# A change to a kernel

A Trainium2 kernel in raw Bass. Each change is traced through the code before it is run; then its result is given, and at the end why.

## The inputs

From the reference program:

~~~python
kernel_name = 'mk_metaformer_d2_conv_nchw256_r2_ea43e9'
~~~

The reference program's inputs, by name, type and shape:

~~~text
x: float32 [8, 128, 64, 64]
L0_conv_w1: float32 [32, 128]
L0_conv_b1: float32 [32]
L0_conv_bn_gamma: float32 [32]
L0_conv_bn_beta: float32 [32]
L0_conv_bn_mean: float32 [32]
L0_conv_bn_var: float32 [32]
L0_conv_w2: float32 [196, 32]
L0_conv_b2: float32 [196]
L0_ffn_gate_w: float32 [128, 8]
L0_ffn_gate_b: float32 [8]
L0_ffn_w1: float32 [8, 128, 512]
L0_ffn_b1: float32 [8, 512]
L0_ffn_w2: float32 [8, 512, 128]
L0_ffn_b2: float32 [8, 128]
L1_conv_weight: float32 [128, 128, 3, 3]
L1_conv_bias: float32 [128]
L1_ffn_W_gat: float32 [128, 16]
L1_ffn_att_src: float32 [4, 4]
L1_ffn_att_dst: float32 [4, 4]
L1_ffn_b_gat: float32 [16]
L1_ffn_ln_gamma: float32 [16]
L1_ffn_ln_beta: float32 [16]
L1_ffn_W1: float32 [4, 128, 256]
L1_ffn_b1: float32 [4, 256]
L1_ffn_W2: float32 [4, 256, 128]
L1_ffn_b2: float32 [4, 128]
L1_ffn_edge_index: int32 [2, 524288]
~~~

## The kernel

This version passes the check below. Parts that the changes do not touch are left out, as marked.

~~~python
from contextlib import ExitStack
import numpy as np
import concourse.bass as bass
from concourse import mybir
ALU = mybir.AluOpType
ACT = mybir.ActivationFunctionType
AX = mybir.AxisListType
F32 = mybir.dt.float32
BF16 = mybir.dt.bfloat16
I32 = mybir.dt.int32
P = 128
B, H, W = 8, 64, 64
HW = H * W
M = B * HW
TILES = HW // P
# ... lines 16 to 19 left out
GC = P // G
OUT = 5
IN = OUT + KS - 1
# ... lines 23 to 31 left out
FE = NEDGE // P
# ... lines 33 to 86 left out
def involution_and_routing(nc, scattered, x, x1, xb, yb, keep, edges, keys, sign, pick, ident, w):
    gates_all = keep
    with ExitStack() as ctx:
        sb = lambda n, s, d: ctx.enter_context(nc.sbuf_tensor(f"a_{n}", s, d))
# ... lines 91 to 94 left out
        bank = [ctx.enter_context(nc.psum_tensor(f"a_bank{i}", [P, NT], F32)) for i in range(8)]
# ... lines 96 to 125 left out
        lg, ex, eq, oh, cum, pos = (shared[:, n * TILES * E0:(n + 1) * TILES * E0].rearrange(
# ... lines 127 to 130 left out
        mx, se, prb, ix, pt, kept, sl = [T1(n) for n in ("mx", "se", "prb", "ix", "pt", "kept", "sl")]
# ... lines 132 to 169 left out
        chain = sem("chain")
# ... lines 171 to 198 left out
        def _(sp):
            sp.dma_start(xr[:], x[0]).then_inc(raw_loaded, 16)
            for dst, src in ((w1t[:], w["w1t"]), (w2t[0:CR].rearrange("k g t -> k (g t)"), w["w2t"]),
# ... lines 202 to 204 left out
                sp.dma_start(dst, src).then_inc(consts, 16)
# ... lines 206 to 227 left out
        def _(pool):
# ... lines 229 to 252 left out
            def patches(i, a):
                if a >= 2:
                    pool.wait_ge(patch_psum, NX4 * i + (PR * (a - 1) - 1) // 4 + 1)
                rows = xp[:, OUT * a:OUT * a + IN]
                nc.gpsimd.tensor_copy(
                    xq[a % 2].rearrange("p (b r c) -> p b r c", r=IN, c=IN),
                    bass.AP(tensor=rows.tensor, offset=rows.offset,
                            ap=[list(rows.ap[0]), [OUT, PR], [PI, IN], [1, IN]])).then_inc(patch_rows, 1)
            def scatter(i):
# ... lines 262 to 268 left out
                pool.sem_inc(ht_free, 1)
# ... lines 270 to 396 left out
        def _(act):
# ... lines 398 to 408 left out
            def exp(i):
                act.wait_ge(shifted, i + 1)
                nc.scalar.activation(ex[:], lg[:], ACT.Exp).then_inc(exps, 1)
# ... lines 412 to 418 left out
            def sums(i, v):
                a, (b0, b1) = v // 3, cols[v % 3]
                act.wait_ge(sum_psum, NS * i + (v + 1))
                for g in range(G):
                    src = bank[6 + v % 2][GC * g:GC * (g + 1), 0:(b1 - b0) * G * NOUT].rearrange(
                        "p (b g r c) -> p b g r c", g=G, r=OUT, c=OUT)[:, :, g]
                    dst = so[GC * g:GC * (g + 1), OUT * a:OUT * (a + 1), OUT * b0:OUT * b1].rearrange(
                        "p r (b c) -> p b r c", c=OUT)
                    last = nc.scalar.copy(dst, src)
                last.then_inc(sum_act, 1)
# ... lines 429 to 432 left out
            for key, from_ in zip(keys, (edges[1], edges[0])):
                act.dma_start(key[:].bitcast(I32), from_).then_inc(keys_loaded, 16)
# ... lines 435 to 476 left out
        def _(dve):
# ... lines 478 to 496 left out
            nc.vector.tensor_tensor(bn[:, 6:7], bn[:, 0:1], bn[:, 3:4], ALU.subtract).then_inc(bn_chain, 1)
# ... lines 498 to 517 left out
            K = 23
            def routing(i):
                n = [0]
                def link(ins):
                    n[0] += 1
                    ins.then_inc(chain, 1)
                    dve.wait_ge(chain, K * i + n[0])
# ... lines 525 to 532 left out
                nc.vector.tensor_tensor(lg[:], lg[:], by_token(mx), ALU.subtract).then_inc(shifted, 1)
# ... lines 534 to 547 left out
                for e in range(E0):
                    last = nc.vector.tensor_tensor_scan(cum[:, :, e], ex[:, :, e], ex[:, :, e],
# ... lines 550 to 618 left out
def experts(nc, y_stored, xb, yb, v, keys, sign, ident, w):
# ... lines 620 to 622 left out
    with ExitStack() as ctx:
        sb = lambda n, s, d=F32: ctx.enter_context(nc.sbuf_tensor(f"b_{n}", s, d))
# ... lines 625 to 628 left out
        bank = [ctx.enter_context(nc.psum_tensor(f"b_bank{i}", [P, NT], F32)) for i in range(8)]
# ... lines 630 to 787 left out
        def _(dve):
            state = {"stage": 0, "turns": 0}
            def sort_step(z):
# ... lines 791 to 794 left out
                if NETWORK[z][0] == "turn":
                    dve.sem_inc(turn_in, 1)
# ... lines 797 to 800 left out
            for n in range(SLABS):
# ... lines 802 to 813 left out
                nc.vector.tensor_tensor(y[:, n % 2], bank[5 + n % 2][:].rearrange("p (k d) -> p k d", d=P),
                                        b2[:, s].unsqueeze(1).broadcast_to([P, 4, P]), ALU.add).then_inc(y_ready, 1)
# ... lines 816 to 820 left out
NH, NE = 4, 4
HF = NH * NE
ROW = HF + NH
N = M
RES = HF + 2 * NH
BIG = 1e30
# ... lines 827 to 829 left out
def combine_conv_sort(nc, x1, yb, x3, hn, rows, adst, v, ends, endtab, keep, pick, ident, w, edges, buf, sign, begun):
# ... lines 831 to 837 left out
    with ExitStack() as ctx:
        sb = lambda n, s, d=F32: ctx.enter_context(nc.sbuf_tensor(f"c_{n}", s, d))
# ... lines 840 to 843 left out
        ps = lambda n: ctx.enter_context(nc.psum_tensor(f"c_{n}", [P, NT], F32))
# ... lines 845 to 887 left out
        iotas, coded_ready, hot_ready, counted = sem("iotas"), sem("coded_ready"), sem("hot_ready"), sem("counted")
        rank_made, totals, rank_chain, idx_ready = sem("rank_made"), sem("totals"), sem("rank_chain"), sem("idx_ready")
# ... lines 890 to 950 left out
        def _(sp):
# ... lines 952 to 966 left out
            for g in range(FIRST, LAST + 1):
# ... lines 968 to 992 left out
                if g == sort_end:
                    sp.wait_ge(done, 1)
                    sp.dma_start(srcs, other[:].bitcast(I32)).then_inc(keys_stored, 16)
                    sp.wait_ge(done, 2)
                    sp.dma_start(dsts, fin[:].bitcast(I32)).then_inc(keys_stored, 16)
# ... lines 998 to 1011 left out
        def _(pool):
# ... lines 1013 to 1045 left out
            pool.wait_ge(idx_ready, 1)
# ... lines 1047 to 1053 left out
        def _(pe):
# ... lines 1055 to 1089 left out
            def factors(i, q, ready, rstd, emptied, sem_):
                pe.wait_ge(ready, i + 1)
                for c in range(HALF * q, HALF * (q + 1)):
                    bank = take("pm", emptied, LT * i + c + 1)
                    nc.tensor.matmul(bank[:], ident[:, c:c + 1].broadcast_to([P, P]), rstd[:], start=True, stop=True).then_inc(sem_, 1)
# ... lines 1095 to 1097 left out
            for g in range(FIRST, LAST + 1):
                for t in turn_slot.get(g, ()):
                    turn(t)
                if 0 <= g - sort_end - 3 < PORTIONS:
                    for c in range(PART * (g - sort_end - 3), PART * (g - sort_end - 2)):
                        if c % 2 == 0:
                            pe.wait_ge(hot_ready, c // 2 + 1)
# ... lines 1105 to 1135 left out
                if var_t_at(g):
                    if g == 7:
                        pe.wait_ge(idx_ready, 1)
# ... lines 1139 to 1230 left out
        def _(dve):
# ... lines 1232 to 1237 left out
            def weigh(i, q):
# ... lines 1239 to 1245 left out
                nc.vector.tensor_tensor(yg[:], yt[:, t], gate.unsqueeze(2).broadcast_to([P, QT, P]),
# ... lines 1247 to 1257 left out
                nc.vector.copy_predicated(flat(yc[:, t]), flat(mask[:]),
                                          zero[:].broadcast_to([P, QT * P])).then_inc(clean, 1)
                dve.wait_ge(clean, n + 5)
                dve.sem_inc(yc_ready, 1)
            state = {"stage": 0, "turns": 0}
            def sort_step(z):
# ... lines 1264 to 1266 left out
                if NETWORK[z][0] == "turn":
                    dve.sem_inc(turn_in, 1)
# ... lines 1269 to 1277 left out
            def block_rank(j):
                dve.wait_ge(rank_got[j % 2], 16 * TILES * (j // 2 + 1))
                c = slice(j * TILES, (j + 1) * TILES)
                nc.vector.tensor_tensor(near[:, j % 2], near_i[:, j % 2],
                                        node[:, c].unsqueeze(2).broadcast_to([P, TILES, BLOCK]),
# ... lines 1283 to 1291 left out
            nc.vector.tensor_copy(iota[:], mask[:, 0:2].rearrange("p a b -> p (a b)").unsqueeze(2).broadcast_to(
# ... lines 1293 to 1301 left out
            for k in range(2):
                nc.vector.tensor_reduce(wg[:, HF + NH * k:HF + NH * (k + 1)],
                                        prod[:, k].rearrange("p (h e) -> p h e", e=NE), AX.X,
                                        ALU.add).then_inc(setup_v, 1)
            dve.sem_inc(setup_v, 1)
            for g in range(FIRST, LAST + 1):
# ... lines 1308 to 1352 left out
                key = fin[:].bitcast(I32)
                if g == sort_end:
                    dve.wait_ge(stage, state["stage"])
                    nc.vector.tensor_scalar(other[:].bitcast(I32), key, (1 << 15) - 1, None,
# ... lines 1357 to 1373 left out
                if 0 <= g - sort_end - 2 < PORTIONS:
# ... lines 1375 to 1379 left out
                    for c in range(first, first + PART, 2):
                        h = hots[:, c // 2 % 8]
                        low, high = (coded[:, d, c:c + 2].unsqueeze(1) for d in range(2))
                        nc.vector.tensor_tensor(h[:, 0:P], iota[:, 0:P], low.broadcast_to([P, P, 2]), ALU.is_equal)
                        nc.vector.tensor_tensor(h[:, P:], iota[:], high.broadcast_to([P, NHI, 2]),
                                                ALU.is_equal).then_inc(hot_ready, 1)
# ... lines 1386 to 1389 left out
                if g == sort_end + 7:
# ... lines 1391 to 1393 left out
                    linked(nc.vector.tensor_tensor(cum, cum, tot, ALU.subtract))
                    linked(nc.vector.tensor_tensor(cum, cum, pvt[:, 0:NTL], ALU.add))
                    linked(nc.vector.tensor_tensor(cum, cum, counts, ALU.subtract))
                    linked(nc.vector.tensor_scalar(cum, cum, -1.0, 0.0, ALU.add, ALU.max))
                    nc.vector.tensor_scalar(tot, cum, float(BLOCK), None, ALU.mult)
                    nc.vector.tensor_copy(last_i[:, 0:NTL], cum).then_inc(idx_ready, 1)
                    dve.wait_ge(idx_ready, 1)
# ... lines 1401 to 1404 left out
                if g == RANGES:
                    dve.wait_ge(ends_psum, 1)
                    linked(nc.vector.tensor_copy(endc, pvt[:, 0:NTL]))
                    linked(nc.vector.tensor_tensor(counts, endc, frst[:, 0:NTL], ALU.subtract))
# ... lines 1409 to 1418 left out
            assert sort_end + 2 <= LAST
        return sems
def partition_starts(nc, adst, dsts, v, ended):
    with ExitStack() as ctx:
        d0 = ctx.enter_context(nc.sbuf_tensor("v_d0", [P, 1], I32))
        a0 = ctx.enter_context(nc.sbuf_tensor("v_a0", [P, NH], F32))
        loaded, got, fixed = (ctx.enter_context(nc.semaphore(f"v_{n}")) for n in ("loaded", "got", "fixed"))
# ... lines 1426 to 1433 left out
        def _(act):
            for handle in ended:
                act.sem_clear(handle)
        @block.gpsimd
        def _(pool):
            pool.wait_ge(loaded, 16)
            nc.gpsimd.indirect_dma_start(a0[:], None, adst, bass.IndirectOffsetOnAxis(ap=d0[:], axis=0)
                                         ).then_inc(got, 16)
COMP = HF + NH
class Chain:
    def __init__(self, eng, sem, base=0):
        self.eng, self.sem, self.base, self.n = eng, sem, base, 0
    def __call__(self, ins):
        self.n += 1
        ins.then_inc(self.sem, 1)
        self.eng.wait_ge(self.sem, self.base + self.n)
# ... lines 1450 to 1452 left out
def node_tables(nodes):
    flat = nodes[:].rearrange("p z c -> p (z c)")
    cut = NTL * ROW
    return (flat[:, 0:cut].rearrange("p (t c) -> p t c", c=ROW),
            flat[:, cut:cut + NTL * NH].rearrange("p (t c) -> p t c", c=NH))
def edge_states(nc, passed, rows, srcs, cont, v, res, hn, ys, ident, att_src, w, nodes, adst):
    U, XG = 64, 12
    UP = U - XG
    TURNS = FE // (2 * U)
    CHUNKS = 2 * TURNS
    UPB, DNB = 2, 2
    HG, HS, PARTS = 8, NHI // 8, 2
    with ExitStack() as ctx:
        sb = lambda n, s, d=F32: ctx.enter_context(nc.sbuf_tensor(f"e_{n}", s, d))
# ... lines 1467 to 1473 stand in the diff
        lowi, lows = sb("lowi", [P, HG], I32), sb("lows", [P, HG])
        highi, highs = sb("highi", [P, HS], I32), sb("highs", [P, HS])
        table, upper = (nodes[:, z].rearrange("p (g s c) -> p g s c", g=HG, s=HS) for z in range(2))
        pieces = sb("pieces", [P, PARTS, HG, HS, HF], mybir.dt.float32r)
        att = sb("att", [P, HF])
        hot = sb("hot", [P, 2, HG, P], mybir.dt.float32r)
        pick = sb("pick", [P, XG, HS])
        prod = sb("prod", [P, 2, HS, HF])
        aprod = sb("aprod", [P, XG, HF])
        same = sb("same", [P, 2, U])
        vd = sb("vd", [P, 2, U, NH])
        row = sb("row", [P, 2, U, ROW])
        neg = sb("neg", [P, U])
        dst = sb("dst", [P, 1 + U, NH])
        mx = sb("mx", [P, 1 + U, NH])
        score = sb("score", [P, U, NH])
        lrel = sb("lrel", [P, U, NH])
        dx = sb("dx", [P, 2, U, NH])
        weight = sb("weight", [P, U, NH])
        msg = sb("msg", [P, U, NH, NE])
        st = sb("st", [P, 2, U, RES])
        h = sb("h", [P, 2, NT])
        hid = sb("hid", [P, 2, NF1, NT])
        y = sb("y", [P, 2, NE, NT])
        w1 = sb("w1", [P, NE, F1])
        w2 = sb("w2", [P, NE, NF1, P])
        b1 = sb("b1", [P, NE, NF1])
        ex = ps("ex", [P, 2, U, NH])
# ... lines 1502 to 1511 left out
        STEP = NE
        TURN = 2 * STEP
        init = sem("init")
        fload = [sem(f"flags_loaded{s}") for s in range(2)]
        gath = [sem(f"gathered{s}") for s in range(2)]
        idx_ready, slot_free, rows_free = sem("idx_ready"), sem("slot_free"), sem("rows_free")
        coded, code_spread, hot_ready = sem("coded"), sem("code_spread"), sem("hot_ready")
        found_psum, masked, picked = sem("found_psum"), sem("masked"), sem("picked")
        chain, dx_ready, ex_ready, st_ready = sem("chain"), sem("dx_ready"), sem("ex_ready"), sem("states_ready")
        stored = [sem(f"stored{s}") for s in range(2)]
        same_c = cont.rearrange("p (n u) -> n p u", u=U)
        v_c = v.rearrange("(p n u) c -> n p u c", p=P, u=U)
        res_c = res.rearrange("(p n u) c -> n p u c", p=P, u=U)
        table_g = rows.rearrange("(s g l) c -> g l s c", g=HG, l=P)
        block = ctx.enter_context(nc.Block())
        @block.sync
        def _(sp):
            sp.dma_start(allidx[:, 0:FE], srcs).then_inc(listed, 16)
            for g in range(HG):
                sp.dma_start(table[:, g], table_g[g][:, :, 0:HF]).then_inc(tabled, 16)
            for dst, src in ((w1[:], w["w1"].rearrange("e d f -> d e f")),
                             (w2[:], w["w2"].rearrange("e (f p) d -> p e f d", p=P)),
                             (b1[:], w["b1"]), (att[:], att_src.broadcast_to([P, HF]))):
                sp.dma_start(dst, src).then_inc(consts, 16)
            def flags(i, s):
                sp.wait_ge(slot_free, 2 * i + s + 1)
                sp.dma_start(same[:, s], same_c[2 * i + s]).then_inc(fload[s], 16)
                sp.dma_start(vd[:, s], v_c[2 * i + s]).then_inc(fload[s], 16)
# ... lines 1540 to 1542 left out
            for out, from_ in zip(node_tables(nodes), (rows, adst)):
                sp.dma_start(out, from_.rearrange("(t p) c -> p t c", p=P)).then_inc(nodes_loaded, 16)
            with sp.Fori(0, TURNS - 1) as i:
                for s in range(2):
                    flags(i, s)
                for s in range(2):
                    sp.wait_ge(up_psum, NF1 * TURN * i + NF1 * STEP * (s + 1))
                    sp.sem_inc(passed, 1)
                    sp.dma_start(h[:, s], hn[2 * i + 2 + s]).then_inc(h_loaded[s], 16)
            for s in range(2):
                flags(TURNS - 1, s)
            sp.wait_ge(nodes_loaded, 32)
        @block.tensor
        def _(pe):
            def spread_code(k):
                s, j = divmod(k % (2 * XG), XG)
                nc.tensor.matmul(spread[:], code[:, s, j:j + 1].broadcast_to([P, P]), ident[:], start=True,
                                 stop=True).then_inc(code_spread, 1)
            pe.wait_ge(consts, 64)
# ... lines 1562 to 1568 stand in the diff
                    pe.wait_ge(masked, 2 * XG * i + (k + 1))
                    for g in range(HG):
                        for q in range(PARTS):
                            mm = nc.tensor.matmul(found[k % 2][:].rearrange("p s c -> p (s c)"), hot[:, k % 2, g],
                                                  pieces[:, q, g].rearrange("p s c -> p (s c)"),
                                                  start=(g == 0 and q == 0), stop=(g == HG - 1 and q == PARTS - 1))
                    mm.then_inc(found_psum, 1)
                def up(n):
                    s, e = divmod(n, NE)
                    if e == 0:
# ... lines 1579 to 1582 left out
                            pe.wait_ge(up_ready, NF1 * TURN * i + (m - UPB + 1))
                        nc.tensor.matmul(bank[m % UPB][:], w1[:, e, f * P:(f + 1) * P], h[:, s], start=True,
                                         stop=True).then_inc(up_psum, 1)
                def down(n):
                    pe.wait_ge(up_ready, NF1 * TURN * i + NF1 * (n + 1))
                    pe.wait_ge(y_ready, TURN * i + (n + 1))
                    for k in range(K1):
                        t = slice(k * P, (k + 1) * P)
                        for f in range(NF1):
                            mm = nc.tensor.matmul(bank[UPB + n % DNB][:, t], hid[:, n % 2, f, t], w2[:, n % NE, f],
# ... lines 1593 to 1609 stand in the diff
            for s in range(2):
                act.sem_inc(y_stored[s], 16)
                act.sem_inc(stored[s], 16)
            act.wait_ge(consts, 64)
            def experts_of(i, s):
                def outputs(n):
                    e = n % NE
                    act.wait_ge(down_psum, TURN * i + (n + 1))
                    if e == 0:
                        act.wait_ge(y_stored[s], 16 * i + 16)
                    nc.scalar.activation(y[:, s, e], bank[UPB + n % DNB][:], ACT.Copy).then_inc(y_ready, 1)
                for n in range(s * STEP, (s + 1) * STEP):
                    for f in range(NF1):
                        m = NF1 * n + f
                        act.wait_ge(up_psum, NF1 * TURN * i + (m + 1))
                        nc.scalar.activation(hid[:, n % 2, f], bank[m % UPB][:], ACT.Gelu,
                                             bias=b1[:, n % NE, f:f + 1]).then_inc(up_ready, 1)
# ... lines 1627 to 1631 left out
            def exps_of(i, s):
                act.wait_ge(dx_ready, 2 * i + s + 1)
                nc.scalar.activation(ex[:], dx[:], ACT.Exp)
                nc.scalar.activation(weight[:], dx[:, 1], ACT.Exp).then_inc(ex_ready, 1)
            def states_of(i, s):
                act.wait_ge(st_ready, 2 * i + s + 1)
                act.dma_start(res_c[2 * i + s], st[:, s]).then_inc(stored[s], 16)
            experts_of(0, 0)
            with act.Fori(0, TURNS - 1) as i:
# ... lines 1641 to 1646 left out
            exps_of(TURNS - 1, 0)
            experts_of(TURNS - 1, 1)
            states_of(TURNS - 1, 0)
            exps_of(TURNS - 1, 1)
            states_of(TURNS - 1, 1)
            for s in range(2):
                act.wait_ge(stored[s], 16 * TURNS + 16)
                act.wait_ge(y_stored[s], 16 * TURNS + 16)
        @block.gpsimd
        def _(pool):
# ... lines 1657 to 1673 stand in the diff
            nc.vector.memset(codei[:, :, CHUNKS:], 0)
            nc.vector.memset(st[:, 1], 0.0)
            nc.vector.memset(dst[:, U], 0.0)
            nc.vector.memset(mx[:, U], -BIG).then_inc(init, 1)
            dve.sem_inc(slot_free, 2)
# ... lines 1679 to 1685 stand in the diff
                                    ALU.logical_shift_right).then_inc(init, 1)
            dve.wait_ge(made, 2)
            nc.vector.tensor_copy(lows[:], lowi[:])
            nc.vector.tensor_copy(highs[:], highi[:])
            dve.wait_ge(init, 2)
            nc.vector.tensor_copy(code[:, 0], codei[:, 0, 0]).then_inc(coded, 1)
            dve.wait_ge(coded, 1)
            dve.wait_ge(consts, 64)
            def one_hot(k, first):
                dve.wait_ge(code_spread, first + (k + 1))
                nc.vector.tensor_tensor(hot[:, k % 2], spread[:].unsqueeze(1).broadcast_to([P, HG, P]),
                                        lows[:].unsqueeze(2).broadcast_to([P, HG, P]), ALU.is_equal
                                        ).then_inc(hot_ready, 1)
            one_hot(0, 0)
            dve.wait_ge(tabled, 16 * HG)
            nc.vector.tensor_scalar(upper.bitcast(I32), table.bitcast(I32), -(1 << 12), None,
                                    ALU.bitwise_and).then_inc(pieced, 1)
            dve.wait_ge(pieced, 1)
            nc.vector.tensor_copy(pieces[:, 0], upper).then_inc(pieced, 1)
# ... lines 1705 to 1714 stand in the diff
                    link(nc.vector.tensor_tensor(pick[:], highs[:].unsqueeze(1).broadcast_to([P, XG, HS]),
                                                 high[:].unsqueeze(2).broadcast_to([P, XG, HS]), ALU.is_equal))
                    for j in range(XG):
                        k = XG * s + j
                        dve.wait_ge(found_psum, 2 * XG * i + (k + 1))
                        nc.vector.tensor_tensor(prod[:, k % 2], found[k % 2][:],
                                                pick[:, j].unsqueeze(2).broadcast_to([P, HS, HF]), ALU.mult
                                                ).then_inc(masked, 1)
                        one_hot(k + 2, 2 * XG * i)
                        dve.wait_ge(masked, 2 * XG * i + (k + 3))
                        nc.vector.tensor_reduce(row[:, s, UP + j, 0:HF], prod[:, k % 2].rearrange("p s c -> p c s"),
                                                AX.X, ALU.add).then_inc(picked, 1)
                    dve.wait_ge(picked, 2 * XG * i + XG * (s + 1))
                    link(nc.vector.tensor_tensor(aprod[:], row[:, s, UP:, 0:HF],
# ... lines 1729 to 1772 stand in the diff
        sem = lambda n: ctx.enter_context(nc.semaphore(f"j_{n}"))
        ps = ctx.enter_context(nc.psum_tensor("j_ps", [P, NT], F32))
        pb = ctx.enter_context(nc.psum_tensor("j_pb", [P, NT], F32))
        ends = sb("ends", [P, RES])
        di = sb("di", [P, 3], I32)
        df = sb("df", [P, 3])
        place = sb("place", [P, 1], I32)
        pf = sb("pf", [P, 4])
        first = sb("first", [P, 1], I32)
        x3 = sb("x3", [P, 3, COMP])
        t3 = sb("t3", [COMP, 3, P])
        neg = sb("neg", [COMP, P])
        mc = sb("mc", [COMP, 1 + P])
        xc = sb("xc", [COMP, 1 + P])
        dx = sb("dx", [COMP, 2, P])
        fr = sb("fr", [P, 2, COMP])
        rr = sb("rr", [P, RES])
        gi = sb("gi", [P, 2], I32)
        d2 = sb("d2", [P, 2, COMP])
        new = sb("new", [P, RES])
        mn = sb("mn", [P, COMP])
        made, loaded, chain, asked, got = sem("made"), sem("loaded"), sem("chain"), sem("asked"), sem("got")
# ... lines 1795 to 1805 left out
        def _(pool):
# ... lines 1807 to 1809 left out
            nc.gpsimd.indirect_dma_start(place[:], None, endtab, bass.IndirectOffsetOnAxis(ap=gi[:, 0:1], axis=0)
                                         ).then_inc(got, 16)
            pool.wait_ge(asked, 2)
            nc.gpsimd.indirect_dma_start(rr[:], None, res, bass.IndirectOffsetOnAxis(ap=gi[:, 0:1], axis=0)
                                         ).then_inc(got, 16)
            pool.wait_ge(asked, 3)
            nc.gpsimd.indirect_dma_start(res, bass.IndirectOffsetOnAxis(ap=gi[:, 1:2], axis=0), new[:], None,
# ... lines 1817 to 1819 left out
        def _(pe):
            pe.wait_ge(made, 2)
            pe.wait_ge(exps, 1)
            for k in range(3):
                mm = nc.tensor.transpose(ps[0:COMP, k * P:(k + 1) * P], x3[:, k], ident[:])
            mm.then_inc(turned, 1)
            pe.wait_ge(exps, 3)
            nc.tensor.transpose(pb[:, 0:COMP], xc[:, 0:P], ident[0:COMP, 0:COMP])
            nc.tensor.transpose(pb[:, COMP:2 * COMP], mc[:, 0:P], ident[0:COMP, 0:COMP]).then_inc(turned, 1)
        @block.scalar
        def _(act):
            act.wait_ge(exps, 2)
            nc.scalar.activation(dx[:], dx[:], ACT.Exp).then_inc(exped, 1)
# ... lines 1833 to 1835 left out
        def _(dve):
            link = Chain(dve, chain)
            by_head = lambda a: a.rearrange("p (h e) -> p h e", e=NE)
# ... lines 1839 to 1842 left out
            nc.vector.tensor_copy(x3[:, 0], ends[:, 0:COMP])
            nc.vector.tensor_copy(by_head(x3[:, 1, 0:HF]), ends[:, COMP:].unsqueeze(2).broadcast_to([P, NH, NE]))
            nc.vector.tensor_copy(x3[:, 1, HF:], ends[:, COMP:])
            nc.vector.tensor_copy(x3[:, 2], df[:, 0:1].broadcast_to([P, COMP])).then_inc(exps, 1)
            dve.wait_ge(turned, 1)
            nc.vector.memset(mc[:, 0:1], -BIG)
            nc.vector.memset(xc[:, 0:1], 0.0)
            nc.vector.memset(neg[:, 0:1], 0.0)
            link(nc.vector.tensor_copy(t3[:], ps[0:COMP, 0:3 * P].rearrange("c (k p) -> c k p", k=3)))
            link(nc.vector.tensor_tensor(neg[:, 1:], t3[:, 2, 1:], t3[:, 2, 0:P - 1], ALU.is_equal))
            link(nc.vector.tensor_scalar(neg[:], neg[:], BIG, -BIG, ALU.mult, ALU.add))
            link(nc.vector.tensor_tensor_scan(mc[:, 1:], neg[:], t3[:, 1], -BIG, ALU.add, ALU.max))
            link(nc.vector.tensor_tensor(dx[:, 0], mc[:, 0:P], neg[:], ALU.add))
            link(nc.vector.tensor_tensor(dx[:, 0], dx[:, 0], mc[:, 1:], ALU.subtract))
            nc.vector.tensor_tensor(dx[:, 1], t3[:, 1], mc[:, 1:], ALU.subtract).then_inc(exps, 1)
            dve.wait_ge(exped, 1)
            link(nc.vector.tensor_tensor(dx[:, 1], dx[:, 1], t3[:, 0], ALU.mult))
            nc.vector.tensor_tensor_scan(xc[:, 1:], dx[:, 0], dx[:, 1], 0.0, ALU.mult, ALU.add).then_inc(exps, 1)
# ... lines 1861 to 1865 left out
            link(nc.vector.tensor_tensor(pf[:, 1:2], pf[:, 0:1], pf[:, 1:2], ALU.subtract))
# ... lines 1867 to 1873 left out
            link(nc.vector.tensor_copy(fr[:], pb[:, 0:2 * COMP].rearrange("p (k c) -> p k c", k=2)))
            dve.wait_ge(got, 32)
            nc.vector.tensor_copy(by_head(d2[:, 0, 0:HF]), rr[:, COMP:].unsqueeze(2).broadcast_to([P, NH, NE]))
            link(nc.vector.tensor_copy(d2[:, 0, HF:], rr[:, COMP:]))
            link(nc.vector.tensor_tensor(mn[:], d2[:, 0], fr[:, 1], ALU.max))
            link(nc.vector.tensor_tensor(d2[:, 0], d2[:, 0], mn[:], ALU.subtract))
            nc.vector.tensor_tensor(d2[:, 1], fr[:, 1], mn[:], ALU.subtract).then_inc(exps, 1)
            dve.wait_ge(exped, 2)
            link(nc.vector.tensor_tensor(new[:, 0:COMP], rr[:, 0:COMP], d2[:, 0], ALU.mult))
            link(nc.vector.tensor_tensor(d2[:, 1], d2[:, 1], fr[:, 0], ALU.mult))
            link(nc.vector.tensor_tensor(new[:, 0:COMP], new[:, 0:COMP], d2[:, 1], ALU.add))
            nc.vector.tensor_copy(new[:, COMP:], mn[:, HF:COMP]).then_inc(asked, 1)
def gates_and_output(nc, x3, ys, y, res, nodes, ends, ident, w):
    last_i, _, has = ends
    RING, DEEP, BANKS, LAG = 6, 3, 4, 2
    T = TILES
    with ExitStack() as ctx:
        sb = lambda n, s, d=F32: ctx.enter_context(nc.sbuf_tensor(f"f_{n}", s, d))
        sem = lambda n: ctx.enter_context(nc.semaphore(f"f_{n}"))
        acc = [ctx.enter_context(nc.psum_tensor(f"f_acc{i}", [P, NT], F32)) for i in range(BANKS)]
        bank = [ctx.enter_context(nc.psum_tensor(f"f_bank{i}", [P, NT], F32)) for i in range(2)]
        unit = ctx.enter_context(nc.psum_tensor("f_unit", [P, NT], F32))
        xo = sb("xo", [P, 2, HW])
        ye = sb("ye", [P, RING, NE, NT])
        diag = sb("diag", [P, DEEP, K1 * NE, P])
# ... lines 1899 to 1903 left out
        g = sb("g", [P, B * T, NE])
        st = sb("st", [P, B * T, RES])
        tr, td = node_tables(nodes)
        par = sb("par", [P, 3, HF])
        e4 = sb("e4", [P, NE])
        es, mh, mn, d0, d1, den = (sb(n, [P, T, NH]) for n in ("es", "mh", "mn", "d0", "d1", "den"))
        agg, tmp = sb("agg", [P, T, HF]), sb("tmp", [P, T, HF])
        hb, mean, var, m1, m2, i1 = (sb(n, [P, T]) for n in ("hb", "mean", "var", "m1", "m2", "i1"))
        made, consts, chain, asks, exped = (sem(n) for n in ("made", "consts", "chain", "asks", "exped"))
# ... lines 1913 to 1917 left out
        stored = [sem(f"stored{s}") for s in range(2)]
# ... lines 1919 to 1921 left out
        def _(sp):
            def load(n):
                sp.dma_start(xo[:, n % 2], x3[n]).then_inc(x_loaded[n % 2], 16)
            def store(n):
                sp.wait_ge(out_ready, LT * (n + 1))
                sp.dma_start(y[n], xo[:, n % 2]).then_inc(stored[n % 2], 16)
            sp.dma_start(b2[:], w["b2"]).then_inc(consts, 16)
            for k, n in enumerate(("b_gat", "ln_gamma", "ln_beta")):
                sp.dma_start(par[:, k], w[n].broadcast_to([P, HF])).then_inc(consts, 16)
            for r in range(STEPS):
# ... lines 1932 to 1939 left out
                if t == 3 and n >= 2:
                    sp.wait_ge(stored[n % 2], 16 * (n // 2))
# ... lines 1942 to 1944 left out
            for s in range(2):
                sp.wait_ge(stored[s], 16 * (B // 2))
        @block.gpsimd
        def _(pool):
            nc.gpsimd.iota(e4[:], pattern=[[1, NE]], base=-NE, channel_multiplier=0,
                           allow_small_or_imprecise_dtypes=True).then_inc(made, 1)
            for n in range(B):
                for t in range(n * T, (n + 1) * T):
                    nc.gpsimd.indirect_dma_start(st[:, t], None, res,
                                                 bass.IndirectOffsetOnAxis(ap=last_i[:, t:t + 1], axis=0)
# ... lines 1955 to 1958 left out
        def _(pe):
# ... lines 1960 to 1965 left out
            def share(r):
# ... lines 1967 to 1975 left out
                for k in range(K1):
                    t = slice(k * P, (k + 1) * P)
                    for e in range(NE):
                        mm = nc.tensor.matmul(acc[r % BANKS][:, t], ye[:, r % RING, e, t],
                                              diag[:, r % DEEP, NE * k + e], start=False,
                                              stop=(k == K1 - 1 and e == NE - 1))
# ... lines 1982 to 1988 left out
        def _(act):
            for n in range(B):
# ... lines 1991 to 2002 left out
                for k in range(K1):
                    last = nc.scalar.activation(gt[:, n % 2, k], bank[n % 2][:, 0:P], ACT.Copy, scale=ranks[:, k:k + 1])
                last.then_inc(gates_turned, 1)
        @block.vector
        def _(dve):
            tt, ts = nc.vector.tensor_tensor, nc.vector.tensor_scalar
            heads = lambda a: a.rearrange("p t (h e) -> p t h e", e=NE)
            link = Chain(dve, chain)
            A4, A16 = [P, T, NH], [P, T, HF]
            per_node = lambda a, s=A4: a[:].unsqueeze(2).broadcast_to(s)
            bh = lambda a: a[:].unsqueeze(3).broadcast_to([P, T, NH, NE])
            by_feature = lambda j: par[:, j].unsqueeze(1).broadcast_to(A16)
# ... lines 2015 to 2021 left out
            def node_gates(n):
# ... lines 2023 to 2033 left out
                yield tt(d1[:], es[:], mn[:], ALU.subtract).then_inc(asks, 1)
# ... lines 2035 to 2062 left out
                yield tt(m2[:], m2[:], m1[:], ALU.subtract).then_inc(asks, 1)
# ... lines 2064 to 2084 left out
            nc.vector.tensor_reduce(mine[:], ident[:].rearrange("p (t e) -> p t e", e=NE), AX.X, ALU.add).then_inc(made, 1)
# ... lines 2086 to 2109 left out
def metaformer(nc, x, y, w):
    scratch = lambda n, s, d=F32: nc.dram_tensor(n, s, d, kind="Internal").ap()
# ... lines 2112 to 2115 left out
    rows, adst = scratch("rows_dram", (M, ROW)), scratch("adst_dram", (M, NH))
# ... lines 2117 to 2121 left out
    with ExitStack() as ctx:
        keep = lambda n, s, d: ctx.enter_context(nc.sbuf_tensor(f"keep_{n}", s, d))
        pick = keep("pick", [P, LT, LT], F32)
        made = ctx.enter_context(nc.semaphore("ident_made"))
# ... lines 2126 to 2138 left out
        passed, scattered = (ctx.enter_context(nc.semaphore(n)) for n in ("passed", "scattered"))
        y_stored = [ctx.enter_context(nc.semaphore(f"rows_stored{s}")) for s in range(2)]
        with ExitStack() as sorting:
            keys = [sorting.enter_context(nc.sbuf_tensor(f"keys{z}", [P, FE], F32)) for z in range(2)]
            routing_sems = involution_and_routing(nc, scattered, x, x1, xb, yb, gates0, (w["src"], w["dst"]),
# ... lines 2144 to 2157 left out
def kernel(**inputs):
# ... lines 2159 to 2162 left out
    row = lambda v: v.reshape(1, -1)
# ... lines 2164 to 2189 left out
~~~

## The check

Each version is built for the chip and then run in the instruction-level simulator with its race detector on. The run must end, and the outputs must be finite and agree with the reference within bounds. A version can fail by a data race, a semaphore race, a deadlock, NaN or inf, wrong values, a read of memory that it has not written, or a refusal by the build. The simulator fills memory that was never written with NaN and refuses most reads of bytes that still belong to an earlier tile.

## Change 1, to the kernel above

~~~diff
--- before.py
+++ after.py
@@ -1467,7 +1467,7 @@
         sem = lambda n: ctx.enter_context(nc.semaphore(f"e_{n}"))
         ps = lambda n, s: ctx.enter_context(nc.psum_tensor(f"e_{n}", s, F32))
         allidx = sb("allidx", [P, FE + 2 * U], I32)
-        idx = sb("idx", [P, 2, UP], I32)
+        idx = sb("idx", [P, 2, U], I32)
         codei = sb("codei", [P, 2, CHUNKS + 1, XG], I32)
         code = sb("code", [P, 2, XG])
         high = sb("high", [P, XG])
@@ -1562,7 +1562,7 @@
             pe.wait_ge(coded, 1)
             spread_code(0)
             pe.wait_ge(pieced, 2 * PARTS - 1)
-            with pe.Fori(0, TURNS) as i:
+            def turn_of(i, looked_up):
                 def look_up(k):
                     pe.wait_ge(hot_ready, 2 * XG * i + (k + 1))
                     spread_code(k + 1)
@@ -1593,17 +1593,23 @@
                                                   start=(f == 0), stop=(f == NF1 - 1))
                     mm.then_inc(down_psum, 1)
                 for s in range(2):
-                    for j in range(2):
-                        look_up(XG * s + j)
+                    if s < looked_up:
+                        for j in range(2):
+                            look_up(XG * s + j)
+                    else:
+                        pe.wait_ge(hot_ready, XG * (CHUNKS - 1) + 1)
+                        spread_code(XG + 1)
                     up(STEP * s)
                     for n in range(STEP * s, STEP * (s + 1)):
                         if n + 1 < STEP * (s + 1):
                             up(n + 1)
                         down(n)
-                    for j in range(2, XG):
-                        look_up(XG * s + j)
-            pe.wait_ge(hot_ready, XG * CHUNKS + 1)
-            spread_code(1)
+                    if s < looked_up:
+                        for j in range(2, XG):
+                            look_up(XG * s + j)
+            with pe.Fori(0, TURNS - 1) as i:
+                turn_of(i, 2)
+            turn_of(TURNS - 1, 1)
         @block.scalar
         def _(act):
             act.sem_inc(y_ready, DNB)
@@ -1657,17 +1663,21 @@
             nc.gpsimd.iota(lowi[:], pattern=[[P, HG]], base=0, channel_multiplier=1).then_inc(made, 1)
             nc.gpsimd.iota(highi[:], pattern=[[1, HS]], base=0, channel_multiplier=0).then_inc(made, 1)
             pool.sem_inc(rows_free, 2)
-            with pool.Fori(0, TURNS) as i:
+            def gather(i, s, columns):
+                pool.wait_ge(rows_free, 2 * i + s + 1)
+                pool.wait_ge(idx_ready, 2 * i + s + 1)
+                pool.sem_inc(passed, 1)
+                for u in range(columns):
+                    nc.gpsimd.indirect_dma_start(row[:, s, u], None, rows,
+                                                 bass.IndirectOffsetOnAxis(ap=idx[:, s, u:u + 1], axis=0)
+                                                 ).then_inc(gath[s], 16)
+            with pool.Fori(0, TURNS - 1) as i:
                 for s in range(2):
-                    pool.wait_ge(rows_free, 2 * i + s + 1)
-                    pool.wait_ge(idx_ready, 2 * i + s + 1)
-                    pool.sem_inc(passed, 1)
-                    for u in range(UP):
-                        nc.gpsimd.indirect_dma_start(row[:, s, u], None, rows,
-                                                     bass.IndirectOffsetOnAxis(ap=idx[:, s, u:u + 1], axis=0)
-                                                     ).then_inc(gath[s], 16)
-            for s in range(2):
-                pool.wait_ge(gath[s], 16 * UP * TURNS)
+                    gather(i, s, UP)
+            gather(TURNS - 1, 0, UP)
+            gather(TURNS - 1, 1, U)
+            pool.wait_ge(gath[0], 16 * UP * TURNS)
+            pool.wait_ge(gath[1], 16 * UP * (TURNS - 1) + 16 * U)
         @block.vector
         def _(dve):
             nc.vector.memset(allidx[:, FE:], 0)
@@ -1679,7 +1689,7 @@
             dve.sem_inc(masked, 2)
             dve.wait_ge(listed, 16)
             for s in range(2):
-                nc.vector.tensor_copy(idx[:, s], allidx[:, s * U:s * U + UP]).then_inc(idx_ready, 1)
+                nc.vector.tensor_copy(idx[:, s], allidx[:, s * U:(s + 1) * U]).then_inc(idx_ready, 1)
             looked_up = allidx[:, 0:FE].rearrange("p (n u) -> p n u", u=U)[:, :, UP:]
             nc.vector.tensor_scalar(codei[:, 0, 0:CHUNKS], looked_up, HG * P - 1, None, ALU.bitwise_and)
             nc.vector.tensor_scalar(codei[:, 1, 0:CHUNKS], looked_up, (HG * P).bit_length() - 1, None,
@@ -1705,10 +1715,10 @@
             nc.vector.tensor_tensor(pieces[:, 1], table, upper, ALU.subtract).then_inc(pieced, 1)
             one_hot(1, 0)
             K = 18
-            with dve.Fori(0, TURNS) as i:
-                for s in range(2):
-                    n = 2 * i + s
-                    link = Chain(dve, chain, K * n)
+            def chunk(i, s, looked_up, ended):
+                n = 2 * i + s
+                link = Chain(dve, chain, K * n)
+                if looked_up:
                     link(nc.vector.tensor_copy(code[:, 1 - s], codei[:, 0, bass.ds(n + 1, 1)].rearrange(
                         "p n u -> p (n u)")))
                     link(nc.vector.tensor_copy(high[:], codei[:, 1, bass.ds(n, 1)].rearrange("p n u -> p (n u)")))
@@ -1729,44 +1739,50 @@
                                                  att[:].unsqueeze(1).broadcast_to([P, XG, HF]), ALU.mult))
                     link(nc.vector.tensor_reduce(row[:, s, UP:, HF:],
                                                  aprod[:].rearrange("p u (h e) -> p u h e", e=NE), AX.X, ALU.add))
-                    link(nc.vector.tensor_copy(mx[:, 0], mx[:, U]))
-                    link(nc.vector.tensor_copy(dst[:, 0], dst[:, U]))
-                    dve.wait_ge(fload[s], 32 * i + 32)
-                    link(nc.vector.tensor_scalar(neg[:], same[:, s], BIG, -BIG, ALU.mult, ALU.add))
-                    for h in range(NH):
-                        last = nc.vector.tensor_tensor_scan(dst[:, 1:, h], same[:, s], vd[:, s, :, h],
-                                                            dst[:, 0, h:h + 1], ALU.mult, ALU.add)
-                    link(last)
-                    dve.sem_inc(slot_free, 1)
-                    dve.wait_ge(gath[s], 16 * UP * i + 16 * UP)
-                    nc.vector.tensor_copy(idx[:, s], allidx[:, bass.ds((2 * i + s + 2) * U, UP)]
+                link(nc.vector.tensor_copy(mx[:, 0], mx[:, U]))
+                link(nc.vector.tensor_copy(dst[:, 0], dst[:, U]))
+                dve.wait_ge(fload[s], 32 * i + 32)
+                link(nc.vector.tensor_scalar(neg[:], same[:, s], BIG, -BIG, ALU.mult, ALU.add))
+                for h in range(NH):
+                    last = nc.vector.tensor_tensor_scan(dst[:, 1:, h], same[:, s], vd[:, s, :, h],
+                                                        dst[:, 0, h:h + 1], ALU.mult, ALU.add)
+                link(last)
+                dve.sem_inc(slot_free, 1)
+                dve.wait_ge(gath[s], 16 * UP * i + 16 * (UP if looked_up else U))
+                if not ended:
+                    nc.vector.tensor_copy(idx[:, s], allidx[:, bass.ds((2 * i + s + 2) * U, U)]
                                           ).then_inc(idx_ready, 1)
-                    link(nc.vector.tensor_tensor(score[:], row[:, s, :, HF:], dst[:, 1:], ALU.add))
-                    link(nc.vector.scalar_tensor_tensor(out=lrel[:], in0=score[:], scalar=0.2, in1=score[:],
-                                                        op0=ALU.mult, op1=ALU.max))
-                    for h in range(NH):
-                        last = nc.vector.tensor_tensor_scan(mx[:, 1:, h], neg[:], lrel[:, :, h], mx[:, 0, h:h + 1],
-                                                            ALU.add, ALU.max)
-                    link(last)
-                    link(nc.vector.tensor_tensor(dx[:, 0], mx[:, 0:U], neg[:].unsqueeze(2).broadcast_to([P, U, NH]),
-                                                 ALU.add))
-                    link(nc.vector.tensor_tensor(dx[:, 0], dx[:, 0], mx[:, 1:], ALU.subtract))
-                    link(nc.vector.tensor_tensor(dx[:, 1], lrel[:], mx[:, 1:], ALU.subtract))
-                    dve.sem_inc(dx_ready, 1)
-                    dve.wait_ge(stored[s], 16 * i + 16)
-                    link(nc.vector.tensor_copy(st[:, s, :, COMP:], mx[:, 1:]))
-                    dve.wait_ge(ex_ready, n + 1)
-                    link(nc.vector.tensor_tensor(msg[:], row[:, s, :, 0:HF].rearrange("p u (h e) -> p u h e", e=NE),
-                                                 ex[:, 1].unsqueeze(3).broadcast_to([P, U, NH, NE]), ALU.mult))
-                    dve.sem_inc(rows_free, 1)
-                    for c in range(COMP):
-                        h = c // NE if c < HF else c - HF
-                        add = msg[:, :, c // NE, c % NE] if c < HF else weight[:, :, h]
-                        last = nc.vector.tensor_tensor_scan(st[:, s, :, c], ex[:, 0, :, h], add,
-                                                            st[:, 1 - s, U - 1, c:c + 1], ALU.mult, ALU.add)
-                    link(last)
-                    dve.sem_inc(st_ready, 1)
-                    assert link.n == K, link.n
+                link(nc.vector.tensor_tensor(score[:], row[:, s, :, HF:], dst[:, 1:], ALU.add))
+                link(nc.vector.scalar_tensor_tensor(out=lrel[:], in0=score[:], scalar=0.2, in1=score[:],
+                                                    op0=ALU.mult, op1=ALU.max))
+                for h in range(NH):
+                    last = nc.vector.tensor_tensor_scan(mx[:, 1:, h], neg[:], lrel[:, :, h], mx[:, 0, h:h + 1],
+                                                        ALU.add, ALU.max)
+                link(last)
+                link(nc.vector.tensor_tensor(dx[:, 0], mx[:, 0:U], neg[:].unsqueeze(2).broadcast_to([P, U, NH]),
+                                             ALU.add))
+                link(nc.vector.tensor_tensor(dx[:, 0], dx[:, 0], mx[:, 1:], ALU.subtract))
+                link(nc.vector.tensor_tensor(dx[:, 1], lrel[:], mx[:, 1:], ALU.subtract))
+                dve.sem_inc(dx_ready, 1)
+                dve.wait_ge(stored[s], 16 * i + 16)
+                link(nc.vector.tensor_copy(st[:, s, :, COMP:], mx[:, 1:]))
+                dve.wait_ge(ex_ready, n + 1)
+                link(nc.vector.tensor_tensor(msg[:], row[:, s, :, 0:HF].rearrange("p u (h e) -> p u h e", e=NE),
+                                             ex[:, 1].unsqueeze(3).broadcast_to([P, U, NH, NE]), ALU.mult))
+                dve.sem_inc(rows_free, 1)
+                for c in range(COMP):
+                    h = c // NE if c < HF else c - HF
+                    add = msg[:, :, c // NE, c % NE] if c < HF else weight[:, :, h]
+                    last = nc.vector.tensor_tensor_scan(st[:, s, :, c], ex[:, 0, :, h], add,
+                                                        st[:, 1 - s, U - 1, c:c + 1], ALU.mult, ALU.add)
+                link(last)
+                dve.sem_inc(st_ready, 1)
+                assert link.n == (K if looked_up else K - 5), link.n
+            with dve.Fori(0, TURNS - 1) as i:
+                for s in range(2):
+                    chunk(i, s, True, False)
+            chunk(TURNS - 1, 0, True, True)
+            chunk(TURNS - 1, 1, False, True)
 def join_partitions(nc, res, dsts, endtab, ident):
     with ExitStack() as ctx:
         sb = lambda n, s, d=F32: ctx.enter_context(nc.sbuf_tensor(f"j_{n}", s, d))
~~~

### Trace

1. Hunks in order.
- `idx` goes from `[P, 2, UP]` to `[P, 2, U]`: 52 to 64 columns per slot.
- PE's loop body becomes `turn_of(i, looked_up)`. It runs for i up to TURNS-2 with 2, then once with 1. In the very last chunk the look-ups are replaced by one wait on `hot_ready` and `spread_code(XG + 1)`; the old tail is gone.
- Pool's body becomes `gather(i, s, columns)`. The last chunk gathers U columns, with final waits on `gath[0]` and `gath[1]`.
- DVE's initial `idx` copies widen to U.
- DVE's body becomes `chunk(i, s, looked_up, ended)`. The look-up part is conditional, the `idx` refill is skipped in the last two chunks, the `gath` threshold depends on the chunk, and the final link count is K or K-5.

2. Space: `idx` grows from 2*52*4 = 416 to 512 bytes per partition, so 96 bytes. The total cannot be formed from the printed lines and the growth is tiny.

3. Is `idx` filled for every gathered column? The initial copies take `allidx[:, s * U:(s + 1) * U]`, shape [P, 64] into `idx[:, s]` of [P, 64]. The refill takes `bass.ds((2 * i + s + 2) * U, U)`. At i=0, s=0 it starts at 2U, chunk 2. At i=TURNS-2, s=1 it starts at (2*TURNS-1)*U and ends at 2*TURNS*U = FE, since `TURNS = FE // (2 * U)`. So the last chunk's 64 indices are all real `srcs` entries, behind the `listed` wait. The zeroed tail of `allidx` is no longer read by a refill.

4. Does `idx_ready` reach what Pool waits for? Two initial increments plus one per looping chunk give 2 + 2(TURNS-1) = 2*TURNS. Gather (TURNS-1, 0) waits 2*TURNS-1, met by chunk (TURNS-2, 0); gather (TURNS-1, 1) waits 2*TURNS, met by chunk (TURNS-2, 1). The skipped refills had no gather behind them. Overwriting `idx[:, s]` still follows DVE's wait for all of that slot's gathers.

5. The riskiest new write is the DMA into `row[:, 1, UP:]`, columns that only DVE wrote before. Can it land while DVE still reads or writes them for chunk (TURNS-2, 1)? Gather (TURNS-1, 1) waits `rows_free` for 2(TURNS-1)+1+1 = 2*TURNS. Pool gives 2, so 2*TURNS-2 DVE increments are needed, the last from chunk index 2*TURNS-3 = (TURNS-2, 1). In it, `dve.sem_inc(rows_free, 1)` follows the linked `msg`, the last reader of `row`; `picked`, the linked `aprod` reduce and the linked `score` come earlier. Chunk (TURNS-1, 0) touches `row[:, 0]` only. In the last chunk, with `looked_up` False, DVE writes no part of `row`, so no second writer exists.

6. Does DVE's read wait for all 64 transfers? `gath[1]` gets 16*UP in each of TURNS-1 turns, then 16*U. DVE waits `16 * UP * i + 16 * U` at i=TURNS-1, which is the exact total, as is Pool's last wait. The DMA page of the Trainium skill warns that DMAs sharing a semaphore can fill one another's counts. Here every wait asks for the full sum of everything issued, and the next slot batch is issued only after DVE's refill past that wait. For `gath[0]` each turn gives 16*UP, and chunk (TURNS-1, 0) has `looked_up` True, so it waits for 16*UP*TURNS. The counts agree.

7. Are the gathered bytes the right ones? `row[:, s, u]` has ROW = HF + NH values and `rows` is (M, ROW). The first 52 columns already use `row[..., HF:]` in `score` straight from the gather, so columns 52 to 63 now carry the same fields, replacing the look-up plus `att` product.

8. Spread and hot hand-offs, with XG=12 and base b = 24(TURNS-1). Chunk (TURNS-1, 0) on DVE still runs `one_hot(k + 2, ...)` for k = 0..11, so up to one_hot(13), which needs `code_spread` b+14. Before the turn PE has emitted spreads up to count b+1. look_up(0) to look_up(11) issue spread_code(1) to spread_code(12), reaching b+13. Then the `else` branch waits `XG * (CHUNKS - 1) + 1` = 12(2*TURNS-1)+1 = b+13, which is one_hot(12), and `spread_code(XG + 1)` makes b+14. one_hot(13) is served.

9. Could that wait cycle? one_hot(12) is issued at k=10, after `found_psum` b+11, which look_up(10) gives, and needs `code_spread` b+13, which look_up(11) issues before its `masked` wait of b+12. `masked` has 2 initial increments, so b+12 is met after k=9's product. At k=11 DVE needs `found_psum` b+12, from look_up(11); then one_hot(13). Its next wait, `masked` b+14, is met by twelve products plus the initial two. No cycle.

10. Buffer reuse there: spread_code(13) overwrites `spread` only after one_hot(12)'s `hot_ready`, so its read is complete. `spread_code(13)` picks divmod(13, 12) = (1, 1), `code[:, 1, 1]`, copied by chunk (TURNS-1, 0) into `code[:, 1 - s]` from codei column 2*TURNS-1, inside CHUNKS. One_hot(13) rewrites `hot[:, 1]` after `found_psum` for look_up(11), its last PE reader. The final one-hots are simply unread.

11. ACT versus PE in the last turn: `exps_of(TURNS-1, 0)` waits `dx_ready` from chunk (TURNS-1, 0), and precedes `experts_of(TURNS-1, 1)`. That chunk needs one_hot(13), whose spread PE issues before `up(STEP * s)` of s=1, so PE does not first need ACT. The loop lines that place `experts_of` for the next s=0 are left out, but the diff does not alter them.

12. Link counts: the look-up part has five links (code, high, pick, aprod, reduce). The rest has mx, dst, neg, dst scan, score, lrel, mx scan, dx, dx, dx, st, msg, state scan: 13 = 18-5. The base for the last chunk is 18(2*TURNS-1), and all earlier chunks add 18 each, so every wait is exact. The assert holds.

13. Does removing the look-up block expose a hazard on DVE? The last chunk now starts with the copy of `mx[:, U]` to `mx[:, 0]`. The earlier mx scan, the dx operations and the state scans were each waited by `link`. `dx` and `weight` reuse is covered by the previous `ex_ready` wait and linked scans. `same`/`vd` keep `fload`, and `slot_free` increments once per chunk as before. `stored` and `passed` totals are unchanged.

14. Names: `looked_up` in `chunk` is a parameter shadowing the earlier view, whose use is finished. `bass.ds(n + 1, 1)` with a plain integer is new; its slice is followed by the same three-dimensional rearrange. Nothing printed shows that an integer start is refused. Plain integers for `i` in waits already occur in `flags(TURNS - 1, s)`.

15. Weighing: no fault was found. The riskiest access is the DMA into `row[:, 1, UP:]`, closed by `pool.wait_ge(rows_free, 2 * i + s + 1)`. Small remaining doubts are integer `bass.ds` and unseen `up` lines with an integer `i`. The forecast is that the version should pass.

Verdict before the run: it passes the check (chance of passing: 89 in 100).

### Result

The version passed the check. It also gave the right result on a Trainium2 chip.

## Why change 1 passed

A near version deadlocked:

~~~text
DeadlockException: Deadlock detected!
simulate(): machine quiescent with 26 timeline(s) still parked — deadlock:
  core 0 I-27763: parked on SemWait { wait: SyncWait { sync_type: semaphore, id: 252, ant_name: Some("e_up_ready"), wait_mode: sem_ge_imm, wait_value: Some(505), wait_reg: None }, receive_overhead_ns: 29 }
  core 0 I-28011: parked on SemWait { wait: SyncWait { sync_type: semaphore, id: 133, ant_name: Some("e_dx_ready"), wait_mode: sem_ge_imm, wait_value: Some(63), wait_reg: None }, receive_overhead_ns: 8 }
[cut]
~~~

From that version to this one:

~~~diff
--- before.py
+++ after.py
@@ -1597,4 +1597,7 @@
                         for j in range(2):
                             look_up(XG * s + j)
+                    else:
+                        pe.wait_ge(hot_ready, XG * (CHUNKS - 1) + 1)
+                        spread_code(XG + 1)
                     up(STEP * s)
                     for n in range(STEP * s, STEP * (s + 1)):
@@ -1608,6 +1611,4 @@
                 turn_of(i, 2)
             turn_of(TURNS - 1, 1)
-            pe.wait_ge(hot_ready, XG * (CHUNKS - 1) + 1)
-            spread_code(1)
         @block.scalar
         def _(act):
~~~

The riskiest place is the last one-hot of chunk (TURNS-1, 0). DVE still runs `one_hot(k + 2, 2 * XG * i)` at k=11, so it needs a spread that no look-up of the last chunk issues any more. The line that keeps it right is `spread_code(XG + 1)`, placed before `up(STEP * s)` for s=1.

The near version issued its extra spread after `turn_of(TURNS - 1, 1)`. The message fits a cycle:
- `e_dx_ready` 63 is `2 * i + s + 1` with i=31, s=0, so TURNS is 32. ACT is parked in `exps_of(TURNS-1, 0)`, ahead of `experts_of(TURNS-1, 1)`.
- `e_up_ready` 505 is NF1*TURN*31 + 9 with NF1=2 and TURN=8, which is 496+9. That is PE in `up(5)`, m=10, needing the first Gelu of `experts_of(TURNS-1, 1)`.
- DVE, likely parked in the cut part, waits in `one_hot(13)` for `code_spread` 744+14=758. PE would raise that only after its expert work.

The kernel before the change was protected because look_up(12), also ahead of `up`, issued spread 13. The rule comes from the code's own waits; the two waits printed in the message, PE's and ACT's, agree with it, and DVE's is not among them.

The trace in hindsight. The forecast was right. Steps 8 and 11 decided it: step 8 found that `one_hot(13)` needs b+14 and that the `else` branch supplies it, and step 11 saw that this spread precedes `up(STEP * s)`, while ACT runs `exps_of(TURNS-1, 0)` before `experts_of(TURNS-1, 1)`. With TURNS=32, b=744 and the wait of b+13 is 757, equal to 12*63+1. 

Step 9 weighs only PE against DVE; step 11 adds ACT, the engine that closes the near version's cycle. Step 11 left the loop's placement of `experts_of` open because those lines are left out; the run shows no deadlock there. Step 14's doubt about integer `bass.ds` and step 15's about unseen `up` lines are settled by the build and the pass.

To carry over. When the last loop trip is peeled and some of its stages dropped, count what a stage running ahead still demands from the dropped ones. Check that the replacement signal is issued before the producer waits on any engine that, directly or through others, waits for that consumer.
